# A change to a kernel

A Trainium2 kernel in raw Bass. Each change is traced through the code before it is run; then its result is given, and at the end why.

## The inputs

The reference program's inputs, by name, type and shape:

~~~text
L0_attn_a_x: float32 [8, 256, 128]
L0_attn_a_Mq: float32 [128, 512]
L0_attn_a_Mk: float32 [128, 512]
L0_attn_a_Mv: float32 [128, 128]
L0_attn_b_wq: float32 [128, 128]
L0_attn_b_w_down: float32 [128, 64]
L0_attn_b_wk_up: float32 [64, 128]
L0_attn_b_wv_up: float32 [64, 128]
L0_attn_b_wo: float32 [128, 128]
L0_ffn_w_gate: float32 [128, 8]
L0_ffn_b_gate: float32 [8]
L0_ffn_W1: float32 [8, 128, 512]
L0_ffn_b1: float32 [8, 512]
L0_ffn_W2: float32 [8, 512, 128]
L0_ffn_b2: float32 [8, 128]
~~~

## The kernel

This version passes the check below. Parts that the changes do not touch are left out, as marked.

~~~python
from contextlib import ExitStack
import numpy as np
import concourse.bass as bass
from concourse import mybir
ALU = mybir.AluOpType
ACT = mybir.ActivationFunctionType
AX = mybir.AxisListType
F32 = mybir.dt.float32
BF16 = mybir.dt.bfloat16
I32 = mybir.dt.int32
U32 = mybir.dt.uint32
P = 128
D = 128
B = 8
T = 256
NT = B * T // P
EPS = 1e-5
HA = 8
KA = 64
VA = D // HA
RT = T // HA
SCALE_A = 1.0 / 8.0
NE = 8
MLP = 512
MC = MLP // P
SLOTS = NT + NE - 1
REGION = NT * P
ROWS = NE * REGION + (SLOTS - NT) * P
HB = 16
DB = D // HB
LAT = 64
PAGE = 32
NPG = T // PAGE
SCALE_B = float(1.0 / np.sqrt(np.float32(DB)))
MASKED = -1e30
class Chain:
    def __init__(self, eng, sem):
        self.eng, self.sem, self.base, self.k = eng, sem, 0, 0
    def inc(self, ins):
        ins.then_inc(self.sem, 1)
        self.k += 1
    def wait(self):
        self.eng.wait_ge(self.sem, self.base + self.k)
    def link(self, ins):
        self.inc(ins)
        self.wait()
    def restart(self, base):
        self.base, self.k = base, 0
def build(nc, x_in, Mq_in, Mk_in, Mv_in, wq_in, wdown_in, wkup_in, wvup_in, wo_in,
          wg_in, bg_in, W1_in, b1_in, W2_in, b2_in, cst_in, sel_in, out, xs_dram):
    with ExitStack() as ctx:
        def sb(name, shape, dt=F32):
            return ctx.enter_context(nc.sbuf_tensor(name, shape, dt))
        def sem(name):
            return ctx.enter_context(nc.semaphore(name))
# ... lines 56 to 60 left out
        def const(name):
            a, b = CST[name]
            return cst[:, a:b]
# ... lines 64 to 72 left out
        QT = sb("QT", [P, 2, HA, P])
        keys = sb("keys", [P, 2 * 2 * 4 * HA * RT])
        KH = keys[:, 0:2 * 4 * HA * RT].rearrange("p (a s j i) -> p a s j i", a=2, s=4, i=RT)
        Va = sb("Va", [P, 2, 2, HA * VA])
        E = sb("E", [P, 4, 2, 2, T])
# ... lines 78 to 81 left out
        OT = sb("OT", [P, 2, 2, 4, RT])
# ... lines 83 to 135 left out
        ms = sb("ms", [P, 2, 2, 24], BF16)
        mT = sb("mT", [24, 2, T], BF16)
        rsum = sb("rsum", [P, 2, HB])
        OTb = vs[:, :, :, :, :].rearrange("p s h c n -> p (s h c n)").rearrange(
# ... lines 140 to 147 left out
        pb = [ctx.enter_context(nc.psum_tensor(f"bank{i}", [P, 512], F32)) for i in range(4)]
        S4 = ctx.enter_context(nc.psum_tensor("S4", [P, 4, 512], F32))
        S = [S4[:, 0:2, :], S4[:, 2:4, :]]
# ... lines 151 to 178 left out
        bs = {k: sem(f"b_{k}") for k in
              ("const", "chain0", "zero", "xb", "p1", "latT", "turnq", "p2", "turnk", "v", "vb", "chain", "split", "rep", "tq", "qT", "tk",
               "kT", "kTa", "s", "max", "mchain", "ms", "mt", "mT", "mrow0", "mrow1", "st", "exp", "pv", "ot", "on", "rsum", "att",
               "at", "attT", "y", "x")}
        b_loaded = sem("b_loaded")
# ... lines 184 to 195 left out
        def own(n, c):
            return n == 3 or (n == 1 and isinstance(c, int) and c >= B - 2)
        def normed(n, c, p):
            if own(n, c):
                return yg[:, 2 * c:2 * c + 2, :]
            return xnb[:, p, :, :]
        def waits(eng, s, value):
            if not isinstance(value, int) or value > 0:
                eng.wait_ge(s, value)
        def live(tile):
            return not isinstance(tile, int) or 0 <= tile < SLOTS
        def there(b):
            return not isinstance(b, int) or 0 <= b < B
        def b_rounds(eng, round_):
            for b in (-1, 0):
                round_(b, b % 2)
            with eng.Fori(0, 2) as h:
                round_(h * 2 + 1, 1)
                round_(h * 2 + 2, 0)
            for b in range(5, B + 1):
                round_(b, b % 2)
        def router_at(b, point):
            return {(5, 0): 1, (6, 0): 2, (7, 0): 3, (7, 1): 4, (7, 2): 5, (7, 3): 6, (8, 0): 7}.get(
                (b, point) if isinstance(b, int) else None)
        def b_parts(eng, chain, p, k):
            def part(i, k):
                m = ((0, 2, 5), (0, 1, 4))[i][k]
                return (qs, ks)[i][:, p, :, :, 8 * m:8 * m + 8].rearrange("p u h d -> p (u h) d")
            def view(t, i):
                return t[:, i, :, :].rearrange("p u (h d) -> p (u h) d", d=DB)
# ... lines 226 to 238 left out
        def slot_steps(eng, step, last):
            held = None
            for s in range(-1, 3):
                held = step(s, s % 2, held)
            each = 6
            with eng.Fori(0, (SLOTS - 5) // each) as k:
                held = None
                for i in range(each):
                    held = step(k * each + (3 + i), (3 + i) % 2, held)
            held = None
            for s in range(SLOTS - 2, last + 1):
                held = step(s, s % 2, held)
# ... lines 251 to 253 left out
        def _(sp):
# ... lines 255 to 280 left out
                def load(s, par):
                    at = sp.value_load(row[0:1, bass.ds(s, 1)], min_val=0, max_val=ROWS - P)
                    waits(sp, f["xt"], s - 1)
                    sp.dma_start(xg[:, par, :], xs_dram[bass.ds(at, P), :]).then_inc(f[f"in{par}"], 16)
# ... lines 285 to 290 left out
            def b_maxima_rows():
                for b in range(B):
                    for i in range(2):
                        sp.wait_ge(bs["mT"], b * 2 + i + 1)
                        for h in range(2):
                            for k in range(3):
                                r = 64 * h + 56 + k
                                j = (h * 3 + k) * 4
                                sp.dma_start(qT[r:r + 1, b % 2, 4 * i:4 * i + 4, :], mT[j:j + 4, i, :]
                                             ).then_inc(bs[f"mrow{i}"], 16)
            ffn_loads(0)
# ... lines 302 to 322 left out
        def _(dve):
            def norm_stats(n, c, p):
                s = norm[n]
                for u in range(2):
                    dve.bn_stats(stat[:, p, u, :], x[:, bass.ds(c * 2 + u, 1), :].squeeze(1)).then_inc(s["stats"], 1)
                dve.wait_ge(s["stats"], c * 2 + 2)
                dve.sem_inc(s["go"], 1)
                for u in range(2):
                    last = dve.bn_aggr(mv[:, p, u, :], stat[:, p, u, :])
                last.then_inc(s["mv"], 1)
            def norm_apply(n, c, p):
                s = norm[n]
                dve.wait_ge(s["rstd"], c + 1)
                if own(n, c):
                    if n == 1:
                        dve.wait_ge(copied, len(copies))
                elif isinstance(c, int) and c < 2:
                    if n > 0:
                        dve.wait_ge(norm[n - 1]["xt"], B)
                        if n == 2:
                            dve.wait_ge(ffn[0][f"scat{p}"], 16 * (NT // 2 - 2))
                else:
                    dve.wait_ge(s["xt"], c - 1)
                    if n % 2:
                        dve.wait_ge(ffn[n // 2][f"scat{p}"], (c - p) * 16)
                for u in range(2):
                    last = dve.tensor_scalar(normed(n, c, p)[:, u, :], x[:, bass.ds(c * 2 + u, 1), :].squeeze(1),
                                             mv[:, p, u, 0:1], rstd[:, p, u:u + 1], ALU.subtract, ALU.mult)
                last.then_inc(s["xn"], 1)
            def route_logits(n, c, p, bank):
# ... lines 353 to 356 left out
                chain.link(dve.tensor_tensor(lg[:, :, :], bank[:, 0:2 * NE].rearrange("p (t e) -> p t e", e=NE),
                                             bg[:, :].unsqueeze(1).to_broadcast([P, 2, NE]), ALU.add))
                chain.link(dve.tensor_reduce(lmax[:, :], lg[:, :, :], AX.X, ALU.max))
                lmb = lmax[:, :].unsqueeze(2).to_broadcast([P, 2, NE])
                chain.inc(dve.tensor_tensor(lsub[:, bass.ds(c * 2, 2), :], lg[:, :, :], lmb, ALU.subtract))
                chain.link(dve.tensor_tensor(cand[:, :, :], lg[:, :, :], lmb, ALU.is_equal))
                chain.link(dve.tensor_tensor(cand[:, :, :], cand[:, :, :],
                                             const("order").unsqueeze(1).to_broadcast([P, 2, NE]), ALU.mult))
                chain.link(dve.tensor_reduce(cmax[:, :], cand[:, :, :], AX.X, ALU.max))
                chain.link(dve.tensor_tensor(onehot[:, :, :], cand[:, :, :],
                                             cmax[:, :].unsqueeze(2).to_broadcast([P, 2, NE]), ALU.is_equal))
# ... lines 368 to 384 left out
            def router_first(n, h):
                if there(h - 2): route_logits(n, h - 2, h % 2, pb[3])
            def router_second(n, h):
                if there(h - 2): route_places(n, h - 2, h % 2, pb[3])
            def a_norm(c):
                if there(c): norm_apply(0, c, c % 2)
                if there(c + 1):
                    dve.wait_ge(x_loaded[(c + 1) // 2], 16)
                    norm_stats(0, c + 1, (c + 1) % 2)
# ... lines 394 to 401 left out
            def a_evacuate(b, p, i):
                dve.wait_ge(a_proj, b * 5 + 2 * i + 1)
                evacuate_a(dve, p, i, 0).then_inc(a_evd, 1)
            def a_step(b, hp, p, lag, nxt):
                g = b * 4 + hp
                dve.wait_ge(a_scores, g + 1)
                dve.tensor_reduce(nmax[:, hp, :], S4[:, 2 * (hp % 2):2 * (hp % 2) + 2, :]
                                  .rearrange("p h (c q) -> p h c q", c=2), AX.X, ALU.max,
                                  negate=True).then_inc(a_max, 1)
                if nxt and hp < 3:
# ... lines 412 to 418 left out
                if isinstance(b, int) and 4 * b + hp + 2 < B:
# ... lines 420 to 422 left out
                    norm_apply(0, 4 * b + hp + 2, hp % 2)
                if hp == 0 and there(b - 3):
                    route_logits(0, b - 3, 1 - p, pb[3])
                if hp == 1:
                    if there(b - 3): route_places(0, b - 3, 1 - p, pb[3])
                if hp == 2:
                    if there(b - 1): dve.wait_ge(a_x, b)
                    if there(b - 2): norm_apply(1, b - 2, p)
                    if there(b - 1):
                        norm_stats(1, b - 1, 1 - p)
            def a_recip(g, q):
                dve.wait_ge(a_exp, g + 1)
                dve.reciprocal(rden[:, q, :], den[:, q, :]).then_inc(a_rden, 1)
            def a_outT(g, q):
                dve.wait_ge(a_av, g + 1)
                dve.tensor_copy(OT[:, :, :, q, :], pb[2][:, 0:128].rearrange("p (h j i) -> p h j i", h=2, j=2)
                                ).then_inc(a_ot, 1)
            def a_add(b, bank=pb[3]):
                dve.wait_ge(a_f, b + 1)
                xs = x[:, bass.ds(b * 2, 2), :]
                dve.tensor_tensor(xs, xs, bank[:, 0:256].rearrange("p (h c) -> p h c", h=2), ALU.add
                                  ).then_inc(a_x, 1)
# ... lines 445 to 492 left out
            def ffn_weights(n):
                f = ffn[n]
                chain = Chain(dve, f["chain"])
                chain.restart(9)
                dve.wait_ge(f["exp"], 2)
                chain.link(dve.tensor_reduce(route_p[:, 1, :], lexp[:, :, :], AX.X, ALU.add))
                chain.link(dve.reciprocal(route_p[:, 0, :], route_p[:, 1, :]))
# ... lines 500 to 524 left out
            def ffn_add(n, c):
                f = ffn[n]
                dve.wait_ge(gathered[c], 32 * n + 32)
                for t in (2 * c, 2 * c + 1):
                    dve.scalar_tensor_tensor(out=x[:, t, :], in0=yg[:, t, :], scalar=route_p[:, 0, t:t + 1],
                                             in1=x[:, t, :], op0=ALU.mult, op1=ALU.add).then_inc(f["x"], 1)
# ... lines 531 to 548 left out
            def b_kT(b, p, i):
                dve.wait_ge(bs["tk"], b * 2 + i + 1)
                src = pb[0][0:64, :].bitcast(BF16).rearrange("p (n t) -> p n t", n=4)
                dve.tensor_copy(kT[0:64, p, 4 * i:4 * i + 4, 0, :], src).then_inc(bs["kT"], 1)
            def b_repeat(b, p):
                dve.wait_ge(bs["split"], b + 1)
                waits(dve, bs["tk"], b * 2 - 2)
                for t, hi, mid in ((qs, (0, 1), (2, 3)), (ks, (0, 2), (1, 3))):
                    v = t[:, p, :, :, :].rearrange("p u h c -> p (u h) c")
                    dst = v[:, :, 8 * hi[1]:8 * hi[1] + 32].rearrange("p n (m d) -> p n m d", d=8)[:, :, 0:4:3, :]
                    dve.tensor_copy(dst, v[:, :, 0:8].unsqueeze(2).to_broadcast([P, 2 * HB, 2, 8]))
                    last = dve.tensor_copy(v[:, :, 8 * mid[1]:8 * mid[1] + 8], v[:, :, 8 * mid[0]:8 * mid[0] + 8])
                last.then_inc(bs["rep"], 1)
            def b_max(b, q):
                if q % 2 == 0:
                    waits(dve, bs["ms"], 2 * b - 1 + q // 2)
                for d in range(2):
                    h0 = 4 * q + 2 * d
                    dve.wait_ge(bs["s"], (b * 4 + q) * 3 + d + 1)
                    dve.tensor_reduce(nm[:, 1, h0:h0 + 2], pb[2 + d][:, :].rearrange("p (h k) -> p h k", h=2),
                                      AX.X, ALU.max, negate=True).then_inc(bs["max"], 1)
                dve.wait_ge(bs["s"], (b * 4 + q) * 3 + 3)
                dve.tensor_reduce(nm[:, 0, 4 * q:4 * q + 4], S4[:, 3, :].rearrange("p (h k) -> p h k", h=4),
                                  AX.X, ALU.max, negate=True).then_inc(bs["max"], 1)
            def b_normal(b, u):
                dve.wait_ge(bs["on"], b * 2 + u + 1)
                o = pb[1][:, :].rearrange("p (h r) -> p h r", r=32)
                dve.reciprocal(rsum[:, u, :], o[:, :, DB]).then_inc(bs["rsum"], 1)
                dve.wait_ge(bs["rsum"], b * 2 + u + 1)
                waits(dve, bs["at"], b)
                dve.tensor_tensor(att[:, u, :].rearrange("p (h d) -> p h d", d=DB), o[:, :, 0:DB],
                                  rsum[:, u, :].unsqueeze(2).to_broadcast([P, HB, DB]), ALU.mult
                                  ).then_inc(bs["att"], 1)
            def b_turn_q(b):
                dve.wait_ge(bs["p1"], b + 1)
                if not isinstance(b, int) or b > 1:
                    dve.wait_ge(bs["split"], b)
                b_turn(b, 0, lambda u: pb[0][:, u * D:(u + 1) * D], bs["turnq"])
            def b_turn_k(b):
                dve.wait_ge(bs["p2"], b + 1)
                b_turn(b, 1, lambda u: pb[0][:, 2 * u * D:(2 * u + 1) * D], bs["turnk"])
            def b_round(b, p):
                n, nn, nnn, l = there(b + 1), there(b + 2), there(b + 3), there(b - 1)
                if isinstance(b, int) and b == 5:
                    dve.wait_ge(bs["x"], 4)
                    for c in range(2):
                        norm_stats(3, c, c)
                b_router(b, 0, (6, 7), router_first)
                if isinstance(b, int) and b == 7:
                    dve.wait_ge(bs["x"], 6)
                    norm_stats(3, 4, 0)
                    b_router(b, 0, (7,), router_second)
                if n: b_kT(b + 1, 1 - p, 0)
                if isinstance(b, int) and b == 5:
                    norm_apply(3, 0, 0)
                if isinstance(b, int) and b in (5, 6):
                    norm_stats(3, b - 3, (b - 3) % 2)
                if l: b_normal(b - 1, 0)
                if isinstance(b, int) and b == 7:
                    norm_apply(3, 4, 0)
                b_router(b, 0, (5, 6), router_second)
                b_router(b, 1, (7,), router_first)
                if n: b_max(b + 1, 0)
                if n: b_max(b + 1, 1)
                if n: b_kT(b + 1, 1 - p, 1)
                if isinstance(b, int) and b == 7:
                    norm_stats(3, 5, 1)
                if l: b_normal(b - 1, 1)
                if isinstance(b, int) and b == 7:
                    norm_apply(3, 5, 1)
                b_router(b, 1, (7,), router_second)
                if isinstance(b, int) and b == 8:
                    norm_apply(3, 6, 0)
                b_router(b, 2, (7,), router_first)
                if n:
                    dve.wait_ge(bs["mt"], b * 2 + 3)
                    waits(dve, bs["mrow0"], (b + 1) * 96)
                    dve.tensor_copy(mT[:, 0, :], pb[2][0:24, 0:P].bitcast(BF16)).then_inc(bs["mT"], 1)
                    b_max(b + 1, 2)
                if nn: b_repeat(b + 2, p)
                if nnn: b_turn_q(b + 3)
                if l:
                    dve.wait_ge(bs["at"], b)
                    dve.tensor_copy(attT[:, :, :], pb[1][:, 0:T].rearrange("p (u t) -> p u t", u=2)
                                    ).then_inc(bs["attT"], 1)
                b_router(b, 0, (8,), router_first)
                b_router(b, 2, (7,), router_second)
                b_router(b, 3, (7,), router_first)
                if n: b_max(b + 1, 3)
                if nnn: b_turn_k(b + 3)
                if l:
                    dve.wait_ge(bs["y"], b)
                    xs = x[:, bass.ds((b - 1) * 2, 2), :]
                    dve.tensor_tensor(xs, xs, pb[1][:, 0:T].rearrange("p (u c) -> p u c", u=2), ALU.add
                                      ).then_inc(bs["x"], 1)
                if isinstance(b, int) and b >= 7:
                    dve.wait_ge(bs["x"], b)
                    norm_stats(3, b - 1, (b - 1) % 2)
                b_router(b, 3, (7,), router_second)
                b_router(b, 0, (8,), router_second)
                if isinstance(b, int) and b in (5, 6):
                    for c in ((1, 2) if b == 5 else (3,)):
                        norm_apply(3, c, c % 2)
            def b_router(b, point, rounds, what):
                if isinstance(b, int) and b in rounds:
                    what(1, router_at(b, point))
            chain0 = Chain(dve, bs["chain0"])
            for c in range(B + 1):
                if c < B:
                    ffn_add(0, c)
                    dve.wait_ge(ffn[0]["x"], 2 * c + 2)
                    norm_stats(2, c, c % 2)
                if c > 0:
                    norm_apply(2, c - 1, (c - 1) % 2)
                if c == 2: b_turn_q(0)
                if c == 3:
                    b_turn_k(0)
                    dve.wait_ge(bs["turnk"], 1)
                if c in (4, 5, 6): b_parts(dve, chain0, 0, c - 4)
                if c == 5: b_turn_q(1)
                if c == 6: b_turn_k(1)
            dve.sem_inc(bs["split"], 1)
            b_repeat(0, 0)
            b_rounds(dve, b_round)
            norm_apply(3, B - 1, 1)
            for h in range(B, B + 2):
                router_first(1, h)
                router_second(1, h)
            dve.wait_ge(ffn[1]["chain1"], 7 * B)
            dve.sem_inc(ffn[1]["exp"], 1)
            ffn_table(1)
            ffn_weights(1)
# ... lines 681 to 684 left out
        def _(act):
            def norm_out(n, c, p, bank):
                s = norm[n]
                act.wait_ge(s["xt"], c + 1)
                if n % 2:
                    dst = xnTb[:, p, :, :]
                elif c < 2:
                    dst = xb[:, c, :].rearrange("p (u t) -> p u t", u=2)
                else:
                    dst = xnT[:, 2 * c:2 * c + 2, :]
                act.copy(dst, bank[:, 0:T].rearrange("p (t c) -> p t c", t=2)).then_inc(s["xnT"], 1)
            norm_out(0, 0, 0, pb[2])
            norm_out(0, 1, 1, pb[3])
            def a_evacuate(b, p, i):
                act.wait_ge(a_proj, b * 5 + 2 * i + 2)
                evacuate_a(act, p, i, 1).then_inc(a_eva, 1)
            def a_step(b, hp, p, lag, nxt):
# ... lines 702 to 712 left out
                if nxt and hp < 2:
                    a_evacuate(b + 1, 1 - p, hp)
                if hp == 3 and there(b - 2):
                    norm_out(1, b - 2, p, pb[3])
                if isinstance(b, int) and 4 * b + hp + 2 < B:
# ... lines 718 to 735 left out
            def ffn_exp(n):
                f = ffn[n]
                act.wait_ge(f["exp"], 1)
                act.activation(lexp[:, :, :], lsub[:, :, :], ACT.Exp).then_inc(f["exp"], 1)
            def ffn_tiles(n):
                f = ffn[n]
                def step(s, par, held):
                    if live(s - 3):
                        at = act.value_load(row[0:1, bass.ds(s - 3, 1)], min_val=0, max_val=ROWS - P)
                    if live(s - 1):
                        act.wait_ge(f["ht"], s)
                        waits(act, f["y"], s - 2)
                        act.activation(hT[:, 1 - par, :, :], S4[:, 3 - par, :].rearrange("p (c t) -> p c t", c=MC),
                                       ACT.Relu).then_inc(f["hT"], 1)
                    if live(s - 3):
                        act.wait_ge(f["yo"], s - 2)
                        act.dma_start(xs_dram[bass.ds(at, P), :], yo[:, 1 - par, :]
                                      ).then_inc(f[f"out{1 - par}"], 16)
                slot_steps(act, step, SLOTS + 2)
            norm_out(1, 6, 0, pb[1])
            norm_out(1, 7, 1, pb[1])
            ffn_exp(0)
            ffn_tiles(0)
            def b_latent(b):
                act.wait_ge(bs["p1"], b + 1)
                waits(act, bs["p2"], b)
                act.copy(latT[:, :], pb[0][0:LAT, T:2 * T]).then_inc(bs["latT"], 1)
            def b_v(b, p):
                act.wait_ge(bs["p2"], b + 1)
                src = pb[0][:, :].rearrange("p (u i h d) -> p u i h d", u=2, i=2, d=DB)
                waits(act, bs["vb"], b - 1)
                act.copy(vst[:, p, :, :].rearrange("p u (h d) -> p u h d", d=DB), src[:, :, 1, :, :]).then_inc(bs["v"], 1)
            def b_qT(b, p, i):
                act.wait_ge(bs["tq"], b * 2 + i + 1)
                src = pb[0][:, :].bitcast(BF16).rearrange("p (n t) -> p n t", n=4)
                act.copy(qT[:, p, 4 * i:4 * i + 4, :], src).then_inc(bs["qT"], 1)
            def b_kT(b, p, i):
                act.wait_ge(bs["tk"], b * 2 + i + 1)
                src = pb[0][64:128, :].bitcast(BF16).rearrange("p (n t) -> p n t", n=4)
                act.copy(kT[64:128, p, 4 * i:4 * i + 4, 1, :], src).then_inc(bs["kTa"], 1)
            def b_exp(b, q):
                act.wait_ge(bs["st"], b * 4 + q + 1)
                waits(act, bs["pv"], b * 4 + q - 1)
                act.activation(Eb[:, q % 2, :, :], S4[:, 0:3, :], ACT.Exp, scale=SCALE_B).then_inc(bs["exp"], 1)
            def b_outT(b, p, q):
                act.wait_ge(bs["pv"], b * 4 + q + 1)
                act.copy(OTb[:, p, q, :], pb[1][:, 0:T]).then_inc(bs["ot"], 1)
            def b_round(b, p):
                n, nnn, c, l = there(b + 1), there(b + 3), there(b), there(b - 1)
                if n: b_qT(b + 1, 1 - p, 0)
                if router_at(b, 0) == 3: b_router(b, 0)
                if l: b_outT(b - 1, 1 - p, 3)
                if router_at(b, 0) in (2, 7): b_router(b, 0)
                if n: b_kT(b + 1, 1 - p, 0)
                if c: b_exp(b, 0)
                if router_at(b, 0) == 1: b_router(b, 0)
                b_router(b, 1)
                if n: b_qT(b + 1, 1 - p, 1)
                if c: b_exp(b, 1)
                if c: b_outT(b, p, 0)
                if n: b_kT(b + 1, 1 - p, 1)
                if c: b_exp(b, 2)
                b_router(b, 2)
                if nnn: b_latent(b + 3)
                if c: b_outT(b, p, 1)
                if nnn: b_v(b + 3, 1 - p)
                if c: b_outT(b, p, 2)
                if c: b_exp(b, 3)
                b_router(b, 3)
                if n:
                    act.wait_ge(bs["mt"], b * 2 + 4)
                    waits(act, bs["mrow1"], (b + 1) * 96)
                    act.copy(mT[:, 1, :], pb[2][0:24, 0:P].bitcast(BF16)).then_inc(bs["mT"], 1)
            def b_router(b, point):
                h = router_at(b, point)
                if h is not None:
                    norm_out(3, h - 1, (h - 1) % 2, pb[2])
            for c in range(B):
                norm_out(2, c, c % 2, pb[2 + c % 2])
                if c in (0, 2): b_latent(c // 2)
                if c in (1, 4): b_v(c // 3, c // 3)
            b_rounds(act, b_round)
            norm_out(3, B - 1, 1, pb[2])
            ffn_exp(1)
            ffn_tiles(1)
        @block.gpsimd
        def _(pool):
            pool.memset(zeros[:, :], 0.0).then_inc(pool_const, 1)
            pool.memset(consts[:, 0, :], EPS).then_inc(pool_const, 1)
            pool.memset(consts[:, 1, :], -0.5).then_inc(pool_const, 1)
            pool.memset(sofar[:, :], 0.0).then_inc(pool_const, 1)
            pool.memset(xnT[:, NT:NT + 2, :], 0.0).then_inc(pool_const, 1)
            pool.wait_ge(pool_const, 5)
            def inverse_deviation(n, c, p):
                s = norm[n]
                pool.wait_ge(s["mv"], c + 1)
                pool.tensor_tensor(rstd[:, p, :], mv[:, p, :, 1], consts[:, 0, :], ALU.add).then_inc(s["vareps"], 1)
                pool.wait_ge(s["vareps"], c + 1)
                pool.tensor_tensor(rstd[:, p, :], rstd[:, p, :], consts[:, 1, :], ALU.pow).then_inc(s["rstd"], 1)
            def scatter(n, c, p):
                f = ffn[n]
                pool.wait_ge(f["pos"], c + 1)
                pool.sem_inc(f["go"], 1)
                for u in range(2):
                    place = pos[:, 2 * c + u:2 * c + u + 1] if own(2 * n + 1, c) else posb[:, p, u:u + 1]
                    pool.indirect_dma_start(out=xs_dram, out_offset=bass.IndirectOffsetOnAxis(place, 0),
                                            in_=normed(2 * n + 1, c, p)[:, u, :], in_offset=None).then_inc(f[f"scat{p}"], 16)
            for c in range(3):
                inverse_deviation(0, c, c % 2)
            pool.memset(Vb[:, :, :, :, :], 0.0).then_inc(bs["const"], 1)
            pool.wait_ge(bs["const"], 1)
            pool.memset(Vb[:, :, :, :, DB:DB + 1], 1.0).then_inc(bs["const"], 1)
            def a_stage(b, p):
                pool.tensor_tensor(xb[:, p, :].rearrange("p (u t) -> p u t", u=2), xnT[:, bass.ds(b * 2, 2), :],
                                   zeros[:, :].unsqueeze(1).to_broadcast([P, 2, P]), ALU.add).then_inc(a_xb, 1)
            def a_values(g, q, p, reuse):
                pool.wait_ge(a_rden, g + 1)
                if reuse:
                    pool.wait_ge(a_av, g - 3)
                v = Va[:, p, :, :].unsqueeze(1).to_broadcast([P, 2, 2, HA * VA])
                r = rden[:, q, :].rearrange("p (h c) -> p h c", h=2).unsqueeze(3).to_broadcast([P, 2, 2, HA * VA])
                pool.tensor_tensor(vs[:, q, :, :, :], v, r, ALU.mult).then_inc(a_vs, 1)
            def a_batch(b, p, lag, ahead):
                for hp in range(4):
# ... lines 860 to 868 left out
                    a_values(b * 4 + hp, hp, p, lag)
                    if hp == 1 and there(b - 3):
                        scatter(0, b - 3, 1 - p)
                    if hp == 2 and there(b - 1):
                        inverse_deviation(1, b - 1, 1 - p)
            for b in range(3):
# ... lines 875 to 888 left out
            def gather(n, c):
                f = ffn[n]
                for t in (2 * c, 2 * c + 1):
                    pool.indirect_dma_start(out=yg[:, t, :], out_offset=None, in_=xs_dram,
                                            in_offset=bass.IndirectOffsetOnAxis(pos[:, t:t + 1], 0)
                                            ).then_inc(gathered[c], 16)
            def all_out(n):
                f = ffn[n]
                pool.wait_ge(f["out0"], 16 * ((SLOTS + 1) // 2))
                pool.wait_ge(f["out1"], 16 * (SLOTS // 2))
            all_out(0)
            for c in range(B + 1):
                if c < B:
                    gather(0, c)
                if c > 0:
                    inverse_deviation(2, c - 1, (c - 1) % 2)
            def b_stage(b, p):
                pool.tensor_tensor(xb[:, p, :].rearrange("p (u t) -> p u t", u=2), xnT[:, bass.ds(b * 2, 2), :],
                                   zeros[:, :].unsqueeze(1).to_broadcast([P, 2, P]), ALU.add).then_inc(bs["xb"], 1)
            def b_split(b, p):
                chain = Chain(pool, bs["chain"])
                chain.restart((b - 1) * 9)
                pool.wait_ge(bs["turnq"], b + 1)
                pool.wait_ge(bs["turnk"], b + 1)
                if isinstance(b, int) and b == 1:
                    pool.wait_ge(bs["split"], 1)
                waits(pool, bs["tk"], b * 2 - 2)
                for k in range(3):
                    b_parts(pool, chain, p, k)
                assert chain.k == 9
                pool.sem_inc(bs["split"], 1)
            def b_maxima(b, i):
                chain = Chain(pool, bs["mchain"])
                chain.restart((b * 2 + i) * 4)
                pool.wait_ge(bs["max"], b * 12 + 6 * i + 6)
                waits(pool, bs["mt"], b * 2 + i - 1)
                def half(t):
                    return t[:, :, 8 * i:8 * i + 8].rearrange("p u (n h) -> p u n h", h=2)
                parts = ms[:, i, :, :].rearrange("p u (h k n) -> p u n h k", h=2, k=3)
                chain.link(pool.tensor_tensor(parts[:, :, :, :, 0], half(nm), zeros[:, 0:16].rearrange(
                    "p (u n h) -> p u n h", u=2, h=2), ALU.add))
                chain.inc(pool.tensor_tensor(half(nmr), half(nm), parts[:, :, :, :, 0], ALU.subtract))
                chain.link(pool.tensor_tensor(parts[:, :, :, :, 1], half(nm), parts[:, :, :, :, 0], ALU.subtract))
                chain.link(pool.tensor_tensor(parts[:, :, :, :, 2], half(nmr), parts[:, :, :, :, 1], ALU.subtract))
                pool.sem_inc(bs["ms"], 1)
            def b_place_v(b, p):
                pool.wait_ge(bs["v"], b + 1)
                waits(pool, bs["pv"], b * 4 - 4)
                z = zeros[:, :].rearrange("p (h d) -> p h d", d=DB)
                for u in range(2):
                    last = pool.tensor_tensor(Vb[:, p, u, :, 0:DB], vst[:, p, u, :].rearrange("p (h d) -> p h d", d=DB), z,
                                              ALU.add)
                last.then_inc(bs["vb"], 1)
            def b_round(b, p):
                if isinstance(b, int) and b == 5:
                    for c in range(2):
                        inverse_deviation(3, c, c)
                if there(b + 1):
                    b_place_v(b + 1, 1 - p)
                if there(b + 2):
                    b_split(b + 2, p)
                if isinstance(b, int) and b in (5, 6):
                    inverse_deviation(3, b - 3, (b - 3) % 2)
                if there(b + 1):
                    b_maxima(b + 1, 0)
                if there(b + 4):
                    pool.wait_ge(bs["latT"], b + 3)
                    b_stage(b + 4, p)
                if there(b + 1):
                    b_maxima(b + 1, 1)
                if isinstance(b, int) and b == 6:
                    scatter(1, 0, 0)
                if isinstance(b, int) and b == 7:
                    inverse_deviation(3, 4, 0)
                    scatter(1, 1, 1)
                    inverse_deviation(3, 5, 1)
                    for c in (2, 3):
                        scatter(1, c, c % 2)
                    inverse_deviation(3, 6, 0)
                    scatter(1, 4, 0)
                if isinstance(b, int) and b == 8:
                    inverse_deviation(3, 7, 1)
                    scatter(1, 5, 1)
            pool.wait_ge(norm[2]["xnT"], B)
            pool.wait_ge(bs["latT"], 1)
            b_stage(2, 0)
            b_rounds(pool, b_round)
            for c in (6, 7):
                scatter(1, c, c % 2)
            all_out(1)
            for c in range(B):
                gather(1, c)
        @block.tensor
        def _(pe):
            def norm_transpose(n, c, p, bank):
                s = norm[n]
                pe.wait_ge(s["xn"], c + 1)
                if n % 2 == 0 and not (n == 0 and c < 2):
                    waits(pe, s["xnT"], c - (0 if n == 0 else 1))
                for u in range(2):
                    last = pe.transpose(bank[:, u * P:(u + 1) * P], normed(n, c, p)[:, u, :], ident)
                last.then_inc(s["xt"], 1)
            def logits(n, c, p, bank):
                pe.wait_ge(norm[2 * n + 1]["xnT"], c + 1)
                for u in range(2):
                    last = pe.matmul(bank[:, u * NE:(u + 1) * NE], xnTb[:, p, u, :], wg[:, :], start=True, stop=True)
                last.then_inc(ffn[n]["logits"], 1)
            def ranks(n, c, bank):
                f = ffn[n]
                pe.wait_ge(f["counts"], c + 1)
                waits(pe, f["chain2"], c * 5)
                pe.matmul(bank[:, 2 * NE:3 * NE], const("ones"), sofar[:, :], start=True, stop=False)
                pe.matmul(bank[:, 2 * NE:3 * NE], const("before"), pair[:, :], start=False, stop=True
                          ).then_inc(f["rank"], 1)
            def totals(n):
                f = ffn[n]
                pe.wait_ge(f["chain2"], 5 * B)
                pe.matmul(pb[3][:, 3 * NE:4 * NE], const("ones"), sofar[:, :], start=True, stop=True
                          ).then_inc(f["totals"], 1)
# ... lines 1008 to 1010 left out
            def a_project(b, p, i, free):
# ... lines 1012 to 1016 left out
                for bank in range(2 if i < 2 else 1):
# ... lines 1018 to 1022 left out
                    if i < 2:
                        M = (Mq, Mk)[i]
# ... lines 1025 to 1038 left out
            def a_values_out(g, q):
                pe.wait_ge(a_vs, g + 1)
                for h in range(2):
                    for c in range(2):
                        for jp in range(4):
                            last = pe.matmul(pb[2][32 * jp:32 * jp + 32, 64 * h:64 * h + 64],
                                             vs[:, q, h, c, 32 * jp:32 * jp + 32],
                                             E[:, q, h, c, 64 * jp:64 * jp + 64], start=(c == 0), stop=(c == 1))
                last.then_inc(a_av, 1)
            def a_final(b, bank=pb[3]):
                pe.wait_ge(a_ot, b * 4 + 4)
                for h in range(2):
                    for jj in range(2):
                        last = pe.matmul(bank[:, h * P:(h + 1) * P], OT[:, h, jj, :, :],
                                         const("pick")[:, jj * P:(jj + 1) * P], start=(jj == 0), stop=(jj == 1))
                last.then_inc(a_f, 1)
            def a_step(b, hp, p, lag, nxt):
# ... lines 1056 to 1067 left out
                last.then_inc(a_scores, 1)
                if hp == 0 and there(b - 3): logits(0, b - 3, 1 - p, pb[3])
                if hp == 1 and there(b - 3): ranks(0, b - 3, pb[3])
                if hp == 3 and there(b - 2):
                    pe.wait_ge(a_x, b)
                    norm_transpose(1, b - 2, p, pb[3])
                if nxt and hp < 3:
                    a_project(b + 1, 1 - p, hp, True)
                if hp == 2 and lag:
                    if there(b - 3):
                        pe.wait_ge(ffn[0]["pos"], b - 2)
                    if isinstance(b, int) and b == 1:
# ... lines 1080 to 1138 left out
                                  ).then_inc(f["h"], 1)
                    if live(s - 1):
                        pe.wait_ge(f["hb"], s)
                        waits(pe, f["hT"], s - 2)
                        for c in range(MC):
                            last = pe.transpose(S4[:, 3 - par, c * P:(c + 1) * P],
                                                hb[:, 1 - par, c * P:(c + 1) * P], ident)
                        last.then_inc(f["ht"], 1)
                    if live(s - 2):
                        pe.wait_ge(f["hT"], s - 1)
                        waits(pe, f["yo"], s - 3)
                        for c in range(MC):
                            last = pe.matmul(pb[1 + par][:, 0:D], hT[:, par, c, :],
                                             W2[:, bass.ds(e2, 1), c, :].squeeze(1), start=(c == 0), stop=(c == MC - 1))
                        last.then_inc(f["y"], 1)
                    return e, before
                slot_steps(pe, step, SLOTS + 1)
            ffn_tiles(0)
            def b_q(b, p):
                if isinstance(b, int) and b < 2:
                    pe.wait_ge(norm[2]["xnT"], b + 1)
                else:
                    pe.wait_ge(bs["xb"], b - 1)
                for u in range(2):
                    pe.matmul(pb[0][:, u * D:(u + 1) * D], xb[:, p, u * P:(u + 1) * P], wq[:, :], start=True, stop=True)
                pe.matmul(pb[0][0:LAT, T:2 * T], wdown[:, :], xb[:, p, :], start=True, stop=True).then_inc(bs["p1"], 1)
            def b_kv(b):
                pe.wait_ge(bs["latT"], b + 1)
                pe.wait_ge(bs["turnq"], b + 1)
                for u in range(2):
                    last = pe.matmul(pb[0][:, 2 * u * D:2 * (u + 1) * D], latT[:, u * P:(u + 1) * P], wkv[:, :],
                                     start=True, stop=True)
                last.then_inc(bs["p2"], 1)
            def b_transpose(src, p, i, done):
                dst = pb[0][:, :].bitcast(BF16)
                for n in range(4):
                    for u in range(2):
                        last = pe.transpose(dst[:, n * T + u * P:n * T + (u + 1) * P],
                                            src[:, p, u, 2 * (4 * i + n):2 * (4 * i + n) + 2, :]
                                            .rearrange("p h c -> p (h c)"), identb[:, :])
                last.then_inc(done, 1)
            def b_tq(b, p, i):
                if i == 0:
                    pe.wait_ge(bs["rep"], b + 1)
                b_transpose(qs, p, i, bs["tq"])
            def b_tk(b, p, i):
                pe.wait_ge(bs["qT"], b * 2 + i + 1)
                b_transpose(ks, p, i, bs["tk"])
            def b_scores(b, p, q):
                if q % 2 == 0:
                    pe.wait_ge(bs["qT"], b * 2 + 1 + q // 2)
                    kT_there(b, q // 2)
                if q % 2 == 0:
                    waits(pe, bs["mT"], b * 2 + q // 2)
                before = (b * 4 + q) * 3 - 2
                for d in range(2):
                    n = 2 * q + d
                    waits(pe, bs["max"], before + d)
                    pe.matmul(pb[2 + d][:, :], qT[:, p, n, P:T], kT[:, p, n, :, :], start=True, stop=True
                              ).then_inc(bs["s"], 1)
                waits(pe, bs["max"], before + 2)
                for d in range(2):
                    n = 2 * q + d
                    last = pe.matmul(S4[:, 3, d * T:(d + 1) * T], qT[:, p, n, 0:P], kT[:, p, n, :, 0:P],
                                     start=True, stop=True)
                last.then_inc(bs["s"], 1)
            def kT_there(b, i):
                pe.wait_ge(bs["kT"], b * 2 + i + 1)
                pe.wait_ge(bs["kTa"], b * 2 + i + 1)
            def b_scoresT(b, p, q):
                if q % 2 == 0:
                    pe.wait_ge(bs[f"mrow{q // 2}"], (b + 1) * 96)
                waits(pe, bs["exp"], b * 4 + q)
                for d in range(2):
                    for h in range(2):
                        n = 2 * q + d
                        pe.matmul(S4[:, d, h * T:(h + 1) * T], kT[:, p, n, h, 0:P], qT[:, p, n, :], start=True, stop=True)
                        last = pe.matmul(S4[:, 2, (2 * d + h) * P:(2 * d + h + 1) * P], kT[:, p, n, h, P:T],
                                         qT[:, p, n, P:T], start=True, stop=True)
                last.then_inc(bs["st"], 1)
            def b_mt(b, i):
                pe.wait_ge(bs["ms"], b * 2 + i + 1)
                for u in range(2):
                    last = pe.transpose(pb[2][0:24, 0:P].bitcast(BF16)[:, u * P:(u + 1) * P], ms[:, i, u, :], identb[:, :])
                last.then_inc(bs["mt"], 1)
            def b_values(b, p, q):
                if q == 0:
                    pe.wait_ge(bs["vb"], b + 1)
                pe.wait_ge(bs["exp"], b * 4 + q + 1)
                for h in range(4):
                    pe.matmul(pb[1][32 * h:32 * h + 32, 0:T], Vb[:, p, 0, 4 * q + h, :],
                              Eb[:, q % 2, h // 2, (h % 2) * T:(h % 2 + 1) * T], start=True, stop=False)
                for h in range(4):
                    last = pe.matmul(pb[1][32 * h:32 * h + 32, P:T], Vb[:, p, 1, 4 * q + h, :],
                                     Eb[:, q % 2, 2, h * P:(h + 1) * P], start=False, stop=True)
                last.then_inc(bs["pv"], 1)
            def b_natural(b, p, u):
                if u == 0:
                    pe.wait_ge(bs["ot"], b * 4 + 4)
                for q in range(4):
                    last = pe.transpose(pb[1][:, q * P:(q + 1) * P], OTb[:, p, q, u * P:(u + 1) * P], ident)
                last.then_inc(bs["on"], 1)
            def b_round(b, p):
                n, nn, nnn, c, l = there(b + 1), there(b + 2), there(b + 3), there(b), there(b - 1)
                if n:
                    if nn:
                        pe.wait_ge(bs["turnk"], b + 3)
                        pe.wait_ge(bs["v"], b + 3)
                    else:
                        kT_there(b, 1)
                    b_tq(b + 1, 1 - p, 0)
                b_router(b, 0, (7,), router_first)
                if l:
                    waits(pe, bs["x"], b - 1)
                    b_values(b - 1, 1 - p, 3)
                b_router(b, 0, (6,), router_first)
                if n: b_tk(b + 1, 1 - p, 0)
                if c: b_scoresT(b, p, 0)
                b_router(b, 0, (7,), router_second)
                b_router(b, 0, (5,), router_first)
                if l: b_natural(b - 1, 1 - p, 0)
                b_router(b, 1, (7,), router_first)
                b_router(b, 0, (5, 6), router_second)
                if n and router_at(b, 0) is not None:
                    pe.wait_ge(norm[3]["xnT"], router_at(b, 0))
                    waits(pe, ffn[1]["pos"], router_at(b, 0) - 1)
                if n:
                    b_scores(b + 1, 1 - p, 0)
                    b_tq(b + 1, 1 - p, 1)
                if c: b_scoresT(b, p, 1)
                if n: b_scores(b + 1, 1 - p, 1)
                if c:
                    waits(pe, bs["att"], b * 2 - 1)
                    b_values(b, p, 0)
                if n: b_tk(b + 1, 1 - p, 1)
                if l:
                    if c: pe.wait_ge(bs["ot"], b * 4 + 1)
                    else: pe.wait_ge(bs["att"], b * 2 - 1)
                    b_natural(b - 1, 1 - p, 1)
                b_router(b, 1, (7,), router_second)
                if c: b_scoresT(b, p, 2)
                b_router(b, 2, (7,), router_first)
                if n:
                    b_mt(b + 1, 0)
                    b_scores(b + 1, 1 - p, 2)
                if nnn: b_q(b + 3, 1 - p)
                if c:
                    if l: pe.wait_ge(bs["att"], b * 2)
                    else: pe.wait_ge(bs["ot"], b * 4 + 1)
                    b_values(b, p, 1)
                if l:
                    pe.wait_ge(bs["att"], b * 2)
                    if c: pe.wait_ge(bs["ot"], b * 4 + 2)
                    for u in range(2):
                        last = pe.transpose(pb[1][:, u * P:(u + 1) * P], att[:, u, :], ident)
                    last.then_inc(bs["at"], 1)
                b_router(b, 2, (7,), router_second)
                if n: b_scores(b + 1, 1 - p, 3)
                if nnn: b_kv(b + 3)
                if l and c: pe.wait_ge(bs["attT"], b)
                if c:
                    pe.wait_ge(bs["ot"], b * 4 + 2)
                    b_values(b, p, 2)
                    b_scoresT(b, p, 3)
                    pe.wait_ge(bs["ot"], b * 4 + 3)
                b_router(b, 3, (7,), router_first)
                b_router(b, 0, (8,), router_first)
                if l:
                    if not c: pe.wait_ge(bs["attT"], b)
                    for u in range(2):
                        last = pe.matmul(pb[1][:, u * D:(u + 1) * D], attT[:, u, :], wo[:, :], start=True, stop=True)
                    last.then_inc(bs["y"], 1)
                if n: b_mt(b + 1, 1)
                b_router(b, 3, (7,), router_second)
                b_router(b, 0, (8,), router_second)
            def router_first(h):
                if h in (1, 2):
                    pe.wait_ge(bs["max"], 12 * (h + 5))
                if h in (1, 2, 3):
                    pe.wait_ge(bs["mT"], 2 * (h + 5))
                if h == 2:
                    pe.wait_ge(pool_const, 6)
                if there(h - 2):
                    waits(pe, ffn[1]["pos"], h - 2)
                    logits(1, h - 2, h % 2, pb[3])
                if there(h - 1):
                    waits(pe, norm[3]["xnT"], h - 1)
                    norm_transpose(3, h - 1, (h - 1) % 2, pb[2])
            def router_second(h):
                if there(h - 2):
                    ranks(1, h - 2, pb[3])
            def b_router(b, point, rounds, what):
                if isinstance(b, int) and b in rounds:
                    what(router_at(b, point))
            pe.wait_ge(b_loaded, 80)
            pe.wait_ge(bs["const"], 2)
            pe.wait_ge(copied, len(copies))
            pe.wait_ge(bs["zero"], 1)
            for c in range(B):
                norm_transpose(2, c, c % 2, pb[2 + c % 2])
                if c == 0: b_q(0, 0)
                if c == 1: b_kv(0)
                if c == 2:
                    pe.wait_ge(bs["turnk"], 1)
                    pe.wait_ge(bs["v"], 1)
                    b_q(1, 1)
                if c == 4:
                    b_kv(1)
            b_rounds(pe, b_round)
            for h in range(B, B + 2):
                router_first(h)
                router_second(h)
            totals(1)
            ffn_tiles(1)
def _constants():
    i = np.arange(P)
# ... lines 1355 to 1363 left out
    cols["order"] = np.tile(NE - np.arange(NE), (P, 1))
    cols["region"] = np.tile(REGION * np.arange(NE), (P, 1))
    cols["steps"] = np.tile(P * np.arange(NT), (P, 1))
    cols["slots"] = np.tile(np.arange(SLOTS), (P, 1))
# ... lines 1368 to 1370 left out
def _select():
    page = np.arange(T)[:, None] // PAGE
    pages = np.arange(NPG)[None, :]
    zero = np.zeros((T, 8))
    qmask = np.concatenate([np.where(page < pages, MASKED, 0.0), zero], 1)
    kmask = np.concatenate([page == pages, zero], 1)
    kmask[:, NPG:NPG + 3] = 1.0
    return np.concatenate([m for c in (qmask, kmask) for m in (c[:P], c[P:])], 1).astype(np.float32)
CST, NCST = {}, 0
# ... lines 1380 to 1382 left out
_INS = ["L0_attn_a_x", "L0_attn_a_Mq", "L0_attn_a_Mk", "L0_attn_a_Mv", "L0_attn_b_wq", "L0_attn_b_w_down",
        "L0_attn_b_wk_up", "L0_attn_b_wv_up", "L0_attn_b_wo", "L0_ffn_w_gate", "L0_ffn_b_gate", "L0_ffn_W1",
        "L0_ffn_b1", "L0_ffn_W2", "L0_ffn_b2"]
def kernel(**inputs):
# ... lines 1387 to 1392 left out
    args = [nc.dram_tensor(n, a.shape, mybir.dt.from_np(a.dtype), kind="ExternalInput").ap()
            for n, a in arrays.items()]
    out = nc.dram_tensor("out_0", (B, T, D), F32, kind="ExternalOutput").ap()
    xs = nc.dram_tensor("slots", (ROWS, D), F32).ap()
# ... lines 1397 to 1400 left out
~~~

## The check

Each version is built for the chip and then run in the instruction-level simulator with its race detector on. The run must end, and the outputs must be finite and agree with the reference within bounds. A version can fail by a data race, a semaphore race, a deadlock, NaN or inf, wrong values, a read of memory that it has not written, or a refusal by the build. The simulator fills memory that was never written with NaN and refuses most reads of bytes that still belong to an earlier tile.

## Change 1, to the kernel above

~~~diff
--- before.py
+++ after.py
@@ -620,12 +620,12 @@
                 if isinstance(b, int) and b == 8:
                     norm_apply(3, 6, 0)
                 b_router(b, 2, (7,), router_first)
+                if n: b_max(b + 1, 2)
+                if nn: b_repeat(b + 2, p)
                 if n:
                     dve.wait_ge(bs["mt"], b * 2 + 3)
                     waits(dve, bs["mrow0"], (b + 1) * 96)
                     dve.tensor_copy(mT[:, 0, :], pb[2][0:24, 0:P].bitcast(BF16)).then_inc(bs["mT"], 1)
-                    b_max(b + 1, 2)
-                if nn: b_repeat(b + 2, p)
                 if nnn: b_turn_q(b + 3)
                 if l:
                     dve.wait_ge(bs["at"], b)
@@ -798,9 +798,9 @@
                 b_router(b, 2)
                 if nnn: b_latent(b + 3)
                 if c: b_outT(b, p, 1)
+                if c: b_exp(b, 3)
                 if nnn: b_v(b + 3, 1 - p)
                 if c: b_outT(b, p, 2)
-                if c: b_exp(b, 3)
                 b_router(b, 3)
                 if n:
                     act.wait_ge(bs["mt"], b * 2 + 4)
@@ -943,14 +943,13 @@
                 if isinstance(b, int) and b == 5:
                     for c in range(2):
                         inverse_deviation(3, c, c)
-                if there(b + 1):
-                    b_place_v(b + 1, 1 - p)
                 if there(b + 2):
                     b_split(b + 2, p)
+                if there(b + 1):
+                    b_maxima(b + 1, 0)
+                    b_place_v(b + 1, 1 - p)
                 if isinstance(b, int) and b in (5, 6):
                     inverse_deviation(3, b - 3, (b - 3) % 2)
-                if there(b + 1):
-                    b_maxima(b + 1, 0)
                 if there(b + 4):
                     pool.wait_ge(bs["latT"], b + 3)
                     b_stage(b + 4, p)
@@ -1188,8 +1187,8 @@
                 if q % 2 == 0:
                     pe.wait_ge(bs["qT"], b * 2 + 1 + q // 2)
                     kT_there(b, q // 2)
-                if q % 2 == 0:
-                    waits(pe, bs["mT"], b * 2 + q // 2)
+                if q % 3 == 0:
+                    waits(pe, bs["mT"], b * 2 + q // 3)
                 before = (b * 4 + q) * 3 - 2
                 for d in range(2):
                     n = 2 * q + d
@@ -1278,9 +1277,7 @@
                 b_router(b, 1, (7,), router_second)
                 if c: b_scoresT(b, p, 2)
                 b_router(b, 2, (7,), router_first)
-                if n:
-                    b_mt(b + 1, 0)
-                    b_scores(b + 1, 1 - p, 2)
+                if n: b_scores(b + 1, 1 - p, 2)
                 if nnn: b_q(b + 3, 1 - p)
                 if c:
                     if l: pe.wait_ge(bs["att"], b * 2)
@@ -1293,13 +1290,15 @@
                         last = pe.transpose(pb[1][:, u * P:(u + 1) * P], att[:, u, :], ident)
                     last.then_inc(bs["at"], 1)
                 b_router(b, 2, (7,), router_second)
-                if n: b_scores(b + 1, 1 - p, 3)
+                if c: b_scoresT(b, p, 3)
+                if n:
+                    b_mt(b + 1, 0)
+                    b_scores(b + 1, 1 - p, 3)
                 if nnn: b_kv(b + 3)
                 if l and c: pe.wait_ge(bs["attT"], b)
                 if c:
                     pe.wait_ge(bs["ot"], b * 4 + 2)
                     b_values(b, p, 2)
-                    b_scoresT(b, p, 3)
                     pe.wait_ge(bs["ot"], b * 4 + 3)
                 b_router(b, 3, (7,), router_first)
                 b_router(b, 0, (8,), router_first)
~~~

### Trace

1. Hunks in order.
 - DVE `b_round`: `b_max(b + 1, 2)` and `b_repeat(b + 2, p)` move ahead of the `mT` copy. Touches `pb[2]`, `pb[3]`, `S4[:, 3]`, `nm`, `qs`/`ks`, `mT`; semaphores `max`, `rep`, `mt`, `mT`.
 - ACT `b_round`: `b_exp(b, 3)` moves ahead of `b_v(b + 3)` and `b_outT(b, p, 2)`. Touches `S4[:, 0:3]`, `Eb[:, 1]`; semaphores `st`, `pv`, `exp`.
 - Pool `b_round`: `b_split` is first, then `b_maxima(b + 1, 0)`, then `b_place_v`. Touches `qs`/`ks`, `ms`, `Vb`; semaphores `split`, `ms`, `vb`.
 - PE `b_scores`: the `mT` wait moves from q = 0, 2 to q = 0, 3.
 - PE `b_round`: `b_mt(b + 1, 0)` moves from before scores q = 2 to before scores q = 3. Touches `pb[2]`.
 - PE `b_round`: `b_scoresT(b, p, 3)` moves ahead of that `b_mt`. Touches `S4[:, 0:3]`.

2. DVE and PE together: can they block each other? Write m = b + 1. DVE now does max q=2 (wait `s` up to 12m+9), repeat (wait `split` ≥ b+3), then the copy (wait `mt` ≥ 2m+1). PE issues scores q=2 before `b_mt`, so the `s` counts arrive without needing the copy. Scores q=3 waits `mT` ≥ 2m + 3//3 = 2m+1, which the copy supplies; its `mt` comes from `b_mt(m, 0)`, issued just before scores q=3. `split` for b+2 comes from the first Pool item of the round, which waits `turnq`/`turnk` ≥ b+3 (earlier DVE work) and `tk` ≥ 2b+2 (batch b, earlier round). No cycle here.

3. ACT move: does `b_exp(b, 3)` wait on something behind it? It waits `st` ≥ 4b+4, from `b_scoresT(b, p, 3)`, and `pv` ≥ 4b+2, from `b_values(b, p, 1)`. PE issues values q=1, the `at` transposes, then scoresT q=3, before scores q=3 and `b_kv`. The PE waits up to there are `exp` ≥ 4b+3, which is `b_exp(b, 2)`, and `ot` ≥ 4b+2, which is `b_outT(b, p, 1)`; both precede the moved exp. `b_v` then waits `p2`, from `b_kv`, which follows. `Eb[:, 1]` is last read by values q=1, which `pv` covers. S4 banks 0 to 2 are rewritten only after `exp` ≥ 4b+3. This closes on those counts.

4. Pool move. `b_maxima(b + 1, 0)` waits `max` ≥ 12m+6, the maxima of q = 0 and 1, which need none of the later Pool work. `b_place_v(b + 1)` waits `v` ≥ b+2 and `pv` ≥ 4b, both reached early. Its consumer `b_values(b + 1, ...)` comes in the next round with `pe.wait_ge(bs["vb"], b + 1)`. `b_v(b + 3)` waits `vb` ≥ b+2, which this round's place supplies. In round -1, place of batch 0 waits `v` ≥ 1, already met. No cycle and no lost ordering.

5. The `mT` wait of `b_scores`. At q=0 it asks for 2m, so `b_mt(m - 1, 1)` has been copied out of `pb[2]`. At q=3 it asks for 2m+1, so the `b_mt(m, 0)` contents have been copied out before scores q=3 overwrite `pb[2]`. At q=2 no `b_mt` content is now in the bank; `before` = 12m+4 covers the q=1 maximum of `pb[2]`. These sides close.

6. Now the opposite direction: who has read scores q=2 out of `pb[2]` before `b_mt(m, 0)` overwrites it? Scores q=2, d=0 writes all of `pb[2 + d][:, :]`, bank `pb[2]`, with `s` = 12m+7. The reader is DVE, `dve.tensor_reduce(nm[:, 1, h0:h0 + 2], pb[2 + d][:, :]...)`, which then makes `max` = 12m+7. `b_mt` writes `pb[2][0:24, 0:P]` after only `pe.wait_ge(bs["ms"], b * 2 + i + 1)`, that is `ms` ≥ 2m+1. That comes from `b_maxima(m, 0)`, whose wait is `max` ≥ 12m+6. One short: count 12m+6 ends q=1; the `pb[2]` read of q=2 is count 12m+7.

7. Round -1 by hand, m = 0. PE: scores q=2 waits `max` ≥ 4, 5 and 6 and raises `s` to 7, 8, 9. With no `c` and no `l`, only `b_q(2)` lies between (wait `xb` ≥ 1, from the stage before the rounds). Then `b_mt(0, 0)` waits `ms` ≥ 1, met after `max` = 6 and four small Pool operations. DVE meanwhile must do `b_kT(0, 1, 1)` if still pending, wait `s` ≥ 7, and reduce 512 columns of `pb[2]`. Nothing makes the transpose wait for it. The first PE wait that covers the read is in scores q=3, `before` = (0*4+3)*3-2 = 7, and it stands after `b_mt`.

8. Could a middle round order it by another route? Round b=2, m=3: the reader's count is 43 and `ms` ≥ 7 rests on `max` ≥ 42. PE waits between scores q=2 and `b_mt`: `xb` ≥ 4 for `b_q(5)`, a Pool stage from an earlier round; `att` ≥ 4, from `b_normal(1, 1)`, which DVE issues before `b_max(3, 2)`; `ot` ≥ 10 and `exp` ≥ 10 and 11, from ACT. ACT's own waits before those are on `st`, `pv`, `p1`, `p2`, `tq`, `tk`, all from PE. Pool's `b_split(4)` precedes the maxima and waits only earlier-round turns. No DVE event later than `b_max(3, 1)` reaches PE. The routes do not close it.

9. Last round with n, b = 6, m = 7: reader count 91, `ms` ≥ 15 from `max` ≥ 90. The router pieces at b=6 sit before scores q=0, so they add nothing. The same gap in every round.

10. Consequence of the gap. The Trainium skill's PSUM page says a TensorE write with a VectorE read in one bank and quadrant must be semaphore-guarded; the hardware does not arbitrate. The transpose writes partitions 0 to 23 of `pb[2]`, which the reduce also reads, so both the bytes and the bank coincide. In the earlier order `b_mt(m, 0)` stood after scores q=1, whose `pb[2]` reading is inside the 12m+6 count, and q=2 then waited `mT` ≥ 2m+1.

11. Remaining place: `qT` rows written by `b_maxima_rows` for i = 0 cover heads-pairs 0 to 3, while scores q = 2 and 3 read pairs 4 to 7. The q = 0, 1 readers finished before `max` 12m+6. This closes. `nm` second half: `b_max` q=2 waits `ms` ≥ 2m, so the old half has been consumed.

12. Weighing: no deadlock was found and the other moves close. The unordered pair, PE transpose into `pb[2]` against DVE reduce of scores q=2 from `pb[2]`, exists from round -1 on every schedule as a missing order; wrong maxima would only be its consequence if the write won. The forecast is a data race on `pb[2]`. The omitted parts (`b_parts`, `b_turn`) hold steps for splitting and turning; the verdict does not rest on them.

Verdict before the run: it fails with a data race (chance of passing: 4 in 100).

### Result

The version failed with a data race.

~~~text
PsumBankConflict: PSUM bank conflict (core 0): DVE READ(bank2) and the earlier PE WRITE(bank2) both use PSUM bank 2, partitions 0-31, and nothing orders them: the earlier instruction is PE instruction #1554 and engine DVE is only synchronized with PE instructions through #1546.
Prior Instruction I-7136 :  PE Matmult out=[dt.bfloat16@bank2_set+128:[[1024, 24], [1, 128]]] in=[dt.bfloat16@identb_set:[[128, 128], [1, 128]], dt.bfloat16@ms_set+24:[[96, 128], [1, 24]]] start_tensor_calc=True stop_tensor_calc=True is_transpose=True tile_size=(128, 32) tile_position=(0, 0)  update:S[b_mt]++1
Current Instruction I-1803 : DVE TensorReduce wait:S[b_s]>=7 out=[dt.float32@nm_set+24:[[32, 128], [1, 2]]] in=[dt.float32@bank2_set:[[512, 128], [256, 2], [1, 256]]] op=AluOpType.max axis=AxisListType.X negate=True  update:S[b_max]++1
~~~

## Trying a fix

Step 6 found it. The message's PE transpose of `ms` is `b_mt(0, 0)`, and its DVE reduce waiting `S[b_s]>=7` is the `pb[2]` half of maxima q=2, count 7. The moved `b_mt` has to wait for `max` ≥ 12m+7.

~~~diff
--- before.py
+++ after.py
@@ -1218,4 +1218,5 @@
             def b_mt(b, i):
                 pe.wait_ge(bs["ms"], b * 2 + i + 1)
+                pe.wait_ge(bs["max"], b * 12 + 3 * i + 7)
                 for u in range(2):
                     last = pe.transpose(pb[2][0:24, 0:P].bitcast(BF16)[:, u * P:(u + 1) * P], ms[:, i, u, :], identb[:, :])
~~~

For i=0 the new count 12m+7 ends exactly the `pb[2]` read of q=2; for i=1 the count 12m+10 is already implied by `ms`. DVE reaches that reduce without needing `b_mt(m, 0)`, since its copy now comes later, so no cycle appears. Only DVE raises `max`, so the count is unambiguous. The remaining risk is a fault in the other moves that the first one hid, perhaps through the omitted `b_turn` or `b_parts`; the printed waits close there. Chance of passing: 91 in 100.

The patched version passed the check.

The run confirms that the race is gone and that the counts close without a deadlock in the simulator; the patched version was not run on a chip. The patch cures the fault. For i = 1 the added wait is redundant, as the try says, and adds no order. Given up is only the overlap of `b_mt(m, 0)` with the `pb[2]` reduce of q = 2, which was the race itself. The moves stay, though none was tested alone.

## Why change 1 failed

The deciding rule, from the code and the message, is that a bank may be rewritten in a quadrant only after the last reader on another engine in that quadrant. Before the change `b_mt` stood ahead of scores q = 2, which then waited for `mT`, so no newer fill lay between the counted maxima and the transpose. A chip would be exposed too: the Trainium skill's PSUM page says TensorE writes and VectorE reads in one bank and quadrant are not arbitrated. The chip case is not run.

The trace in hindsight. The forecast was right. Steps 6 and 7 decided it. Step 1 ("`b_split` is first") and step 2 ("the first Pool item of the round") are false in round 5: `b_split` is there preceded by two `inverse_deviation(3, c, c)` calls. Step 7 is false in "The first PE wait that covers the read is in scores q=3, `before` = (0*4+3)*3-2 = 7": the `mT` ≥ 1 wait stands ahead of it there, and the DVE copy it awaits follows that reduce. Step 7's `b_kT(0, 1, 1)` is `b_kT(0, 0, 1)`, since p is 1 in round -1, and it cannot be still pending there: scores q = 2 has already waited `kT` ≥ 2. Step 8 is false in "No DVE event later than `b_max(3, 1)` reaches PE": `b_kT(3, 1, 1)` and `b_normal(1, 1)` come later on DVE and reach PE through `kT` ≥ 8 and `att` ≥ 4, but both precede `b_max(3, 2)`, so the gap stays. Step 8's `b_split(4)` waits not only turns but also `tk` ≥ 6, and step 3's list of PE waits leaves out `xb` and `att`. None of these touches the finding. The patched version agrees with steps 2 to 5 finding no deadlock. The finding rests on no left-out lines, and the run showed no second fault.

To carry over. When a write into a shared PSUM bank moves past a later fill of that bank, recount whether its semaphore covers the reader of that newer fill, not only the reader before it.
